# A change to a kernel

A Trainium2 kernel in raw Bass. Each change is traced through the code before it is run; then its result is given, and at the end why.

## The inputs

From the reference program:

~~~python
kernel_name = 'mk_prb_d4_jaxref_r8_68fd24'
~~~

The reference program's inputs, by name, type and shape:

~~~text
L0_attn_x: float32 [1, 1024, 256]
L0_attn_wq: float32 [256, 256]
L0_attn_wk: float32 [256, 256]
L0_attn_wv: float32 [256, 256]
L0_attn_wo: float32 [256, 256]
L0_attn_fq1_w: float32 [16, 16]
L0_attn_fq1_b: float32 [16]
L0_attn_fq2_w: float32 [16, 16]
L0_attn_fq2_b: float32 [16]
L0_attn_fk1_w: float32 [16, 16]
L0_attn_fk1_b: float32 [16]
L0_attn_fk2_w: float32 [16, 16]
L0_attn_fk2_b: float32 [16]
L0_attn_norm_w: float32 [16]
L0_ffn_gate_cp: float32 [2033]
L0_ffn_up_cp: float32 [2033]
L0_ffn_down_cp: float32 [2033]
L1_attn_wq: float32 [256, 2048]
L1_attn_wk: float32 [256, 2048]
L1_attn_wv: float32 [256, 2048]
L1_attn_wo: float32 [2048, 256]
L1_ffn_gate_w: float32 [256, 7]
L1_ffn_expert_bias: float32 [7]
L1_ffn_shared_w1: float32 [1, 256, 256]
L1_ffn_shared_w2: float32 [1, 128, 256]
L1_ffn_routed_w1: float32 [7, 256, 256]
L1_ffn_routed_w2: float32 [7, 128, 256]
L2_attn_Wi: float32 [256, 256]
L2_attn_Wf: float32 [256, 256]
L2_attn_Wg: float32 [256, 256]
L2_attn_Wo: float32 [256, 256]
L2_attn_g_norm_weight: float32 [256]
L2_ffn_weight: float32 [256, 256]
L2_ffn_bias: float32 [256]
L3_attn_W_in: float32 [256, 256]
L3_attn_b_in: float32 [256]
L3_attn_W_gx: float32 [8, 32, 16]
L3_attn_b_gx: float32 [8, 16]
L3_attn_W_ga: float32 [8, 32, 16]
L3_attn_b_ga: float32 [8, 16]
L3_attn_a_real: float32 [128]
L3_attn_a_imag: float32 [128]
L3_attn_W_out: float32 [256, 256]
L3_attn_b_out: float32 [256]
L3_ffn_w_gate_up: float32 [2048, 256]
L3_ffn_w_proj: float32 [256, 1024]
~~~

## The kernel

This version passes the check below. Parts that the changes do not touch are left out, as marked.

~~~python
import numpy as np
from contextlib import ExitStack
import concourse.bass as bass
from concourse import mybir
F32 = mybir.dt.float32
F32R = mybir.dt.float32r
BF16 = mybir.dt.bfloat16
U8 = mybir.dt.uint8
I32 = mybir.dt.int32
ALU = mybir.AluOpType
ACT = mybir.ActivationFunctionType
AX = mybir.AxisListType
P = 128
T, D = 1024, 256
NT = T // P
KD = D // P
BW = 512
NB = T // BW
TPB = BW // P
EPS = 1e-5
H0, DK0 = 16, 16
HG = P // DK0
I0 = 1024
NI = I0 // P
N_CTRL = int(I0 * D / 128.9)
SPB = I0 * D // P
WIN = 5
POW = 4
SPR = WIN * POW
H1, DH = 16, 128
WINDOW = 128
SC1 = float(DH) ** -0.5
ER = 7
E1 = ER + 1
CAP = T // ER
ROUNDS, REST = CAP // 8, CAP % 8
assert ROUNDS % 2 == 0 and REST and ROUNDS // 2 < H1
PAD = -4.0
TAKEN = -2.0
CH = 64
NCH = T // CH
GRP = 64
ROUND = 1.5 * 2.0 ** 23
TWO_PI = float(np.float32(6.2831845))
TINY = 2.0 ** -100
TERN = (2 * I0 * D + D * I0) // P
TG = TERN // GRP
# ... lines 48 to 50 left out
ARENA, ZONE = 22000, 17500
ALL = slice(None)
C_ID, C_CAUSAL, C_BD, C_WIN, C_ONE = 0, 128, 256, 384, 640
C_PAR = 768
C_COS = 770
A_Q, A_K, A_V, A_O = 0, 512, 1024, 1536
A_BD = 2048
A_COL = A_BD + 4 * P
A_END = A_COL + 5
R_LB, R_END = 0, D
B_W, B_LW, B_GW = 0, 4 * KD * D, 4 * KD * D + KD * D
B_GATE = B_GW + KD
B_BIAS = B_GATE + KD * ER
B_END = B_BIAS + 1
D_IN, D_OUT, D_BD, D_COL = 0, KD * D, 2 * KD * D, 2 * KD * D + 2 * KD * 64
D_END = D_COL + 6
def build(nc, dram, out):
    ctx = ExitStack()
    with ctx:
        def sb(name, cols, dt=F32, parts=P):
            return ctx.enter_context(nc.sbuf_tensor(name, [parts, cols], dt))
        def sem(name):
            return ctx.enter_context(nc.semaphore(name))
        x = sb("x", NT * D)[:, :].rearrange("p (t d) -> p t d", t=NT)
        xT = sb("xT", KD * T)[:, :].rearrange("p (k t) -> p k t", k=KD)
        const = sb("const", C_COS)[:, :]
        rows = sb("rows", R_END, parts=1)[:, :]
        lB = sb("lB", B_END)[:, :]
        lD = sb("lD", D_END)[:, :]
# ... lines 80 to 89 left out
        with nc.sbuf_tensor("arena0", [P, ARENA0], F32) as arena0:
            pass
        arena = sb("arena", ARENA)
        zone = sb("zone", ZONE)
        ps = [ctx.enter_context(nc.psum_tensor(f"bank{b}", [P, BW], F32))[:, :] for b in range(8)]
# ... lines 95 to 99 left out
        class Carve:
            def __init__(self, memory, at=0):
                self.memory, self.at = memory, at
            def cols(self, n):
                self.at += n
                assert self.at <= self.memory.shape[1], self.at
                return self.memory[:, self.at - n:self.at]
            def grid(self, a, n):
                return self.cols(a * n).rearrange("p (a n) -> p a n", a=a)
        def parts(pair):
            return [t.bitcast(F32R) for t in pair]
        bank_full = [sem(f"bank{b}_full") for b in range(8)]
        uses, counts, left_by, turn = [0] * 8, {}, [None] * 8, [0]
        class Group:
            pass
        def group(ready, bank=None):
            g, b = Group(), turn[0] % 8 if bank is None else bank
            turn[0] += bank is None
            uses[b] += 1
            counts[ready] = counts.get(ready, 0) + 1
            g.ps, g.full_sem, g.full = ps[b], bank_full[b], (bank_full[b], uses[b])
            g.ready_sem, g.ready, g.free = ready, (ready, counts[ready]), left_by[b]
            left_by[b] = g.ready
            return g
        def groups(ready, *shape):
            if not shape:
                return group(ready)
            return [groups(ready, *shape[1:]) for _ in range(shape[0])]
        def step(ins, done):
            ins.then_inc(done, 1)
            counts[done] = counts.get(done, 0) + 1
            return counts[done]
        x_loaded, const_loaded, spline_loaded, mask_loaded = (
            sem("x_loaded"), sem("const_loaded"), sem("spline_loaded"), sem("mask_loaded"))
        lA_loaded, lB_loaded, lD_loaded, rows_loaded, raw_loaded = (
            sem("lA_loaded"), sem("lB_loaded"), sem("lD_loaded"), sem("rows_loaded"), sem("raw_loaded"))
        dve_done, act_done, pool_done = sem("dve_done"), sem("act_done"), sem("pool_done")
        ln_var, ln_inv, xn_ready, xT_ready, x_added = (
            sem("ln_var"), sem("ln_inv"), sem("xn_ready"), sem("xT_ready"), sem("x_added"))
        spl_x, spl_first, spl_done = sem("spl_x"), sem("spl_first"), sem("spl_done")
        raw0_ready, v0_ready, f2_ready, f1_ready = (
# ... lines 141 to 150 left out
        aff_ready, score_ready, wsel_ready, wcol_ready, topk = (
            sem("aff_ready"), sem("score_ready"), sem("wsel_ready"), sem("wcol_ready"), sem("topk"))
        rope_half, qk_ready, v1_ready, smax_ready, exp_done, rinv_ready, prob_ready, pT_ready, oT1_ready = (
            sem("rope_half"), sem("qk_ready"), sem("v1_ready"), sem("smax_ready"), sem("exp_done"),
            sem("rinv_ready"), sem("prob_ready"), sem("pT_ready"), sem("oT1_ready"))
        w1e_loaded, w2e_loaded = [sem("w1e_loaded0"), sem("w1e_loaded1")], [sem("w2e_loaded0"), sem("w2e_loaded1")]
        esilu_ready, ehid_ready = sem("esilu_ready"), sem("ehid_ready")
# ... lines 158 to 192 left out
        V = [m.cols(SPB) for _ in range(3)]
# ... lines 194 to 212 left out
        def by_group(t):
            return t.rearrange("p (g e) -> p g e", e=GRP)
        def tern_part(n):
            return by_group(w16[:, n * I0:(n + 1) * I0])
        def tern_group(what, n):
            gn = I0 // GRP
            return tern_s[:, what * TG + n * gn:what * TG + (n + 1) * gn].unsqueeze(2).to_broadcast([P, gn, GRP])
        m, z = Carve(arena), Carve(zone)
        xn1 = m.grid(NT, D)
# ... lines 222 to 225 left out
        wv2 = [z.grid(KD, 2 * DH) for _ in range(2)]
        wo2p = [z.cols(D) for _ in range(2)]
        xT1 = [z.grid(KD, T) for _ in range(2)]
        qT1, kT1, v1 = m.cols(T), m.cols(T), m.grid(NT, 2 * DH)
# ... lines 230 to 232 left out
        pT1 = m.cols(NT * 2 * P).rearrange("p (t s q) -> p t s q", t=NT, s=2)
        oT1 = [z.cols(T) for _ in range(2)]
        rsum, rinv, nmax = m.cols(NT), m.cols(NT), m.cols(NT)
        aff, affT = m.grid(NT, ER), m.cols(T)[0:ER, :]
        beats = m.cols(ER * NT * ER).rearrange("p (o t e) -> p o t e", o=ER, t=NT)
# ... lines 238 to 278 left out
        for c in range(NT):
            g_s0.append(groups(st_ready, 4))
            g_gu0.append([(group(silu_ready), group(hid_ready)) for _ in range(NB)])
            g_kv0.append(group(kv_read) if c < NT - 1 else None)
            g_o0.append(group(osq_ready))
        g_down0 = groups(x_added, NT // 2)
        g_oT0 = groups(oT_ready, NB, KD)
        g_wo0 = groups(x_added, NT // 2)
        g_xT[1] = groups(xT_ready, NB, KD)
        g_affT = [group(affT_ready, 3 + b) for b in range(NB)]
        g_aff = group(aff_ready, 5)
        g_sT = [group(topk, 6 + b) for b in range(NB)]
        HEAD0 = dict(uses=list(uses), added=counts[x_added], left=list(left_by))
        PER_HEAD = [0, 0, 2, 2, 2, 2, 3, 3]
        for b in range(8):
            uses[b] += PER_HEAD[b] * H1
        counts[x_added] += 4 * H1
        WSEL = dict(uses=uses[0])
        uses[0] += 1
        EXP0 = dict(uses=list(uses), added=counts[x_added])
        for b in range(8):
            uses[b] += 2 * (E1 // 2)
        counts[x_added] += E1 * 4
        LAST_ADDS = [4 * a + 2 * b + j for b in range(NB) for a in range(2) for j in range(2)]
        left_by = [(x_added, counts[x_added] - 7 + LAST_ADDS.index(b)) for b in range(8)]
        turn[0] = 0
        g_xT[2], g_gate2 = [None] * NB, [[[None] * NB for _ in range(KD)] for _ in range(3)]
# ... lines 306 to 311 left out
        g_bwT = group(bwT_ready)
        g_ffn2 = groups(x_added, NT // 2)
        g_wT3 = groups(wT3_ready, TERN // (8 * P))
        g_ms2 = group(ms2_ready)
        g_wo2 = groups(x_added, NT // 2)
        g_xT[3] = groups(xT_ready, NB, KD)
        g_xh3 = groups(xh_ready, NB, KD)
        g_gate3 = groups(gate3_ready, 2, NB)
        FIRST, SUMS = [(turn[0] + n) % 8 for n in range(4)], [(turn[0] + 4 + n) % 8 for n in range(4)]
        g_gu3 = [[(group(silu_ready, FIRST[2 * b]), group(hid_ready, FIRST[2 * b + 1])) for b in range(NB)] for _ in range(NI)]
        g_out3 = [group(x_added, b) for b in FIRST]
        g_ms3 = group(ms3_ready, FIRST[0])
        g_down3 = [group(x_added, b) for b in SUMS]
        block = ctx.enter_context(nc.Block())
        @block.sync
        def _(sp):
# ... lines 328 to 335 left out
            sp.dma_start(lD, dram["lD"]).then_inc(lD_loaded, 16)
            sp.wait_ge(x_added, HEAD0["added"])
            sp.dma_start(wqk, dram["qk"][0]).then_inc(wqk_loaded, 16)
            sp.dma_start(cosT, dram["cossin"][:, 0:T]).then_inc(cs_loaded, 16)
# ... lines 340 to 345 left out
            def next_weights(h):
                sp.wait_ge(wqk_split, h + 1)
                sp.dma_start(wqk, dram["qk"][h + 1]).then_inc(wqk_loaded, 16)
                sp.wait_ge(wo_split, h + 1)
                sp.dma_start(wo1, dram["wo"][h + 1]).then_inc(wo_loaded, 16)
# ... lines 351 to 371 left out
        def _(pe):
            def reuse(g):
                if g.free:
                    pe.wait_ge(*g.free)
            def turn_xn(layer, xn, b):
                for k in range(KD):
                    g = g_xT[layer][b][k]
                    reuse(g)
                    for tt in range(TPB):
                        t = b * TPB + tt
                        pe.wait_ge(xn_ready, NT * layer + t + 1)
                        last = pe.transpose(g.ps[:, tt * P:(tt + 1) * P], xn[:, t, k * P:(k + 1) * P], ident)
                    last.then_inc(g.full_sem, 1)
            def wide(g, weight, act, b):
                reuse(g)
                for k in range(KD):
                    last = pe.matmul(g.ps, weight(k), act[:, k, b * BW:(b + 1) * BW], start=(k == 0), stop=(k == KD - 1))
                last.then_inc(g.full_sem, 1)
            def tall(g, p, terms):
                reuse(g)
                for tt in range(2):
                    ops = terms(2 * p + tt)
                    for n, (lhs, rhs) in enumerate(ops):
                        last = pe.matmul(g.ps[:, tt * D:(tt + 1) * D], lhs, rhs, start=(n == 0), stop=(n == len(ops) - 1))
                last.then_inc(g.full_sem, 1)
            def tok(t):
                return slice(t * P, (t + 1) * P)
            def split_product(dst, terms, open_end=False):
                for n, ((lhi, llo), (rhi, rlo)) in enumerate(terms):
                    pe.matmul(dst, lhi, rhi, start=(n == 0), stop=False)
                    pe.matmul(dst, lhi, rlo, start=False, stop=False)
                    last = pe.matmul(dst, llo, rhi, start=False, stop=(n == len(terms) - 1 and not open_end))
                return last
            def cut(pair, *at):
                return [t[at] for t in pair]
            pe.wait_ge(spline_loaded, 48)
            for w in range(3):
# ... lines 409 to 443 left out
            for c in range(NT):
# ... lines 445 to 470 left out
                for j in range(4):
                    pe.wait_ge(*g_s0[c][j].ready)
                    for a in range(4):
                        half, par = divmod(a, 2)
                        h = half * HG + 2 * j + par
                        last = pe.matmul(g.ps[:, h * DK0:(h + 1) * DK0], st0[c % 2][:, j, a, :], v0[:, c, h * DK0:(h + 1) * DK0],
                                         start=(c == 0 and j == 0 and a == 0), stop=(j == 3 and a == 3), skip_group_check=True)
                last.then_inc(g.full_sem, 1)
            pe.wait_ge(*g_spl[2][-1][1].ready)
# ... lines 480 to 497 left out
                g = g_affT[b]
                reuse(g)
                for k in range(KD):
                    last = pe.matmul(g.ps[0:ER, :], lB[:, B_GATE + k * ER:B_GATE + (k + 1) * ER], xT[:, k, b * BW:(b + 1) * BW],
                                     start=(k == 0), stop=(k == KD - 1))
                last.then_inc(g.full_sem, 1)
            def project_qk(h, j, pair=None):
                mm, b = 1 - j % 2, j // 2
                if j == 0:
                    pe.wait_ge(wqk_split, h + 1)
                if j < 2 and pair is not None:
                    pe.wait_ge(v1_ready, pair * 4 + (3 + j))
                elif j >= 2 or not isinstance(h, int):
                    pe.wait_ge(rope_half, h * 4 + (j - 1))
                split_product(ps[j % 2], [(cut(parts(wqk2), ALL, tok(mm * KD + k)), cut(parts(xT1), ALL, k, slice(b * BW, (b + 1) * BW)))
                                          for k in range(KD)]).then_inc(qk_full, 1)
            def project_v(pair, p):
                if p == 0:
                    pe.wait_ge(wv_split, pair + 1)
                if p < 2:
                    pe.wait_ge(rope_half, pair * 8 + (3 + p))
                else:
                    pe.wait_ge(v1_ready, pair * 4 + (p - 1))
                for tt in range(2):
                    last = split_product(ps[p % 2][:, tt * D:(tt + 1) * D], [(cut(parts(xT1), ALL, k, tok(2 * p + tt)), cut(parts(wv2), ALL, k))
                                                                             for k in range(KD)])
                last.then_inc(v_full, 1)
            def scores(h, gs):
                for g in gs:
                    pe.wait_ge(qk_ready, h * 4 + (2 if g < 2 else 4))
                    if g >= 2:
                        pe.wait_ge(smax_ready, h * 4 + (g - 1))
                    for tt in range(2):
                        t = 2 * g + tt
                        lo = P if t == 0 else 0
                        last = pe.matmul(ps[2 + g % 2][:, tt * 2 * P + lo:(tt + 1) * 2 * P], qT1[:, tok(t)],
                                         kT1[:, t * P - P + lo:t * P + P], start=True, stop=True)
                    last.then_inc(bank_full[2 + g % 2], 1)
            def turn_probs(h, g):
                pe.wait_ge(exp_done, h * 4 + (g + 1))
                if g >= 2:
                    pe.wait_ge(pT_ready, h * 4 + (g - 1))
                for tt in range(2):
                    for s in range(2):
                        t = 2 * g + tt
                        if t or s:
                            last = pe.transpose(ps[4 + g % 2][:, tok(2 * tt + s)], S1[:, t, tok(s)], ident)
                last.then_inc(bank_full[4 + g % 2], 1)
            def weigh_values(h, pair, c, g):
                mine = slice(c * DH, (c + 1) * DH)
                pe.wait_ge(pT_ready, h * 4 + (g + 1))
                if g % 2 == 0:
                    pe.wait_ge(x_added, h * 4 + (HEAD0["added"] - 1 + g // 2))
                if g == 0:
                    pe.wait_ge(v1_ready, pair * 4 + 4)
                for tt in range(2):
                    t = 2 * g + tt
                    if t:
                        pe.matmul(ps[6 + g // 2][:, tok(t % TPB)], v1[:, t - 1, mine], pT1[:, t, 0, :], start=True, stop=False)
                    last = pe.matmul(ps[6 + g // 2][:, tok(t % TPB)], v1[:, t, mine], pT1[:, t, 1, :], start=(t == 0), stop=True)
                if g % 2:
                    last.then_inc(bank_full[6 + g // 2], 1)
            def project_out(h, p):
                if p == 0:
                    pe.wait_ge(wo_split, h + 1)
                pe.wait_ge(oT1_ready, h * 2 + (p // 2 + 1))
                if p == 1:
                    pe.wait_ge(oT1_ready, h * 2 + 2)
                if p >= 2:
                    pe.wait_ge(x_added, h * 4 + (HEAD0["added"] + p - 1))
                for tt in range(2):
                    last = split_product(ps[6 + p % 2][:, tt * D:(tt + 1) * D], [(cut(parts(oT1), ALL, tok(2 * p + tt)), parts(wo2p))])
                last.then_inc(bank_full[6 + p % 2], 1)
            def head(pair, c, more=True, more_v=True):
                h, next_pair = pair * 2 + c, None if c else pair
                if more:
                    project_qk(h + 1, 0, next_pair)
                scores(h, [2])
                if more:
                    project_qk(h + 1, 1, next_pair)
                scores(h, [3])
                turn_probs(h, 0)
                turn_probs(h, 1)
                if more:
                    project_qk(h + 1, 2)
                weigh_values(h, pair, c, 0)
                turn_probs(h, 2)
                if more:
                    project_qk(h + 1, 3)
                weigh_values(h, pair, c, 1)
                turn_probs(h, 3)
                weigh_values(h, pair, c, 2)
                weigh_values(h, pair, c, 3)
                if c and more_v:
                    project_v(pair + 1, 0)
                if more:
                    scores(h + 1, [0, 1])
                for p in range(NT // 2):
                    project_out(h, p)
                    if c and more_v and p < NT // 2 - 1:
                        project_v(pair + 1, p + 1)
            pe.wait_ge(*g_xT[1][NB - 1][KD - 1].ready)
            for left in HEAD0["left"][0:2]:
                pe.wait_ge(*left)
            for j in range(4):
# ... lines 603 to 611 left out
            for b in range(NB):
# ... lines 613 to 616 left out
                last.then_inc(g.full_sem, 1)
            for left in HEAD0["left"]:
                pe.wait_ge(*left)
            scores(0, [0, 1])
# ... lines 621 to 625 left out
            pe.wait_ge(wsel_ready, 1)
            pe.wait_ge(x_added, EXP0["added"])
            for t in range(NT):
                last = pe.transpose(ps[0][:, t * ER:(t + 1) * ER], wT1[:, tok(t)], ident[0:ER, 0:ER])
            last.then_inc(bank_full[0], 1)
            pe.wait_ge(wcol_ready, 1)
            with pe.Fori(0, E1 // 2) as i:
                for a in range(2):
                    pe.wait_ge(w1e_split[a], i + 1)
                    for j in range(4):
                        b, n = divmod(j, 2)
                        pe.wait_ge(x_added, i * 8 + (EXP0["added"] + 4 * a + j - 7))
                        split_product(ps[4 * a + j], [(cut(parts(w1e2[a]), ALL, tok(k * KD + n)), cut(parts(xT1), ALL, k, slice(b * BW, (b + 1) * BW)))
                                                      for k in range(KD)]).then_inc(bank_full[4 * a + j], 1)
                for a in range(2):
                    pe.wait_ge(w2e_split[a], i + 1)
                    for j in range(4):
                        pe.wait_ge(ehid_ready, i * 4 + (2 * a + j // 2 + 1))
                        for tt in range(2):
                            last = split_product(ps[4 * a + j][:, tt * D:(tt + 1) * D], [(cut(parts(ehid2), ALL, a, tok(2 * j + tt)), parts(w2e2[a]))])
                        last.then_inc(bank_full[4 * a + j], 1)
            def gate2(n, half, b):
                base = B_W + (1, 0, 2)[n] * KD * D + half * P
                wide(g_gate2[n][half][b], lambda k: lB[:, base + k * D:base + k * D + P], xT, b)
# ... lines 650 to 714 left out
            def hidden_of(q):
                for b in range(NB):
                    for n, g in enumerate(g_gu3[q][b]):
                        reuse(g)
                        for k in range(KD):
                            weight = gu_T[:, k, n * I0 + q * P:n * I0 + (q + 1) * P].bitcast(F32R)
                            for m, part in enumerate(parts(xT3)):
                                last = pe.matmul(g.ps, weight, part[:, k, b * BW:(b + 1) * BW], start=(k == 0 and m == 0), stop=(k == KD - 1 and m == 1))
                        last.then_inc(g.full_sem, 1)
# ... lines 724 to 742 left out
            for k, (part, ready) in enumerate(((hre, hre3_ready), (him, h3_ready))):
                pe.wait_ge(ready, 1)
                for p, g in enumerate(g_out3):
                    if k == 0:
                        reuse(g)
                    for tt in range(2):
                        last = pe.matmul(g.ps[:, tt * D:(tt + 1) * D], part[:, tok(2 * p + tt)], lD[:, D_OUT + k * D:D_OUT + (k + 1) * D],
                                         start=(k == 0 and tt == 0), stop=(k == 1 and tt == 1), skip_group_check=True)
                    if k == 1:
                        last.then_inc(g.full_sem, 1)
# ... lines 753 to 760 left out
        def _(act):
            act.dma_start(const, dram["const"]).then_inc(const_loaded, 16)
            act.dma_start(rows, dram["rows"]).then_inc(rows_loaded, 16)
            def keep_xT(layer, blocks=range(NB)):
                for b in blocks:
                    for k in range(KD):
                        g = g_xT[layer][b][k]
                        act.wait_ge(*g.full)
                        act.activation(xT[:, k, b * BW:(b + 1) * BW], g.ps, ACT.Copy).then_inc(g.ready_sem, 1)
# ... lines 770 to 791 left out
            for mm in range(4):
                for b in range(NB):
# ... lines 794 to 798 left out
                    if mm < KD:
                        act.activation(f2s[:, n % 2, :], g.ps, ACT.Identity, scale=DK0 ** -0.5, bias=small[:, 8:9]).then_inc(g.ready_sem, 1)
                    else:
                        act.activation(f2s[:, n % 2, :], g.ps, ACT.Identity, bias=lA[:, A_COL + 3:A_COL + 4]).then_inc(g.ready_sem, 1)
            for p in range(NT // 2):
# ... lines 804 to 829 left out
                for k in range(KD):
                    g = g_oT0[b][k]
                    act.wait_ge(*g.full)
                    act.activation(oT0[:, k, b * BW:(b + 1) * BW], g.ps, ACT.Copy, scale=lA[:, A_COL + 4:A_COL + 5]).then_inc(g.ready_sem, 1)
            for b in range(NB):
                for k in range(KD):
                    g, at = g_xT[1][b][k], slice(b * BW, (b + 1) * BW)
                    act.wait_ge(*g.full)
                    act.activation(xT1[0][:, k, at].bitcast(F32R), g.ps, ACT.Copy).then_inc(xT_hi, 1)
                    act.activation(xT[:, k, at], g.ps, ACT.Copy).then_inc(xT1_kept, 1)
            def round_wv(pair):
                act.wait_ge(wv_loaded, pair * 16 + 16)
                if not isinstance(pair, int):
                    act.wait_ge(v_full, pair * 4)
                act.activation(wv2[0].bitcast(F32R), wv1.rearrange("p (k c) -> p k c", k=KD), ACT.Copy).then_inc(wv_hi, 1)
            def keep_v(pair):
                for p in range(NT // 2):
                    act.wait_ge(v_full, pair * 4 + (p + 1))
                    act.activation(v1[:, 2 * p:2 * p + 2, :], ps[p % 2].rearrange("p (t d) -> p t d", t=2), ACT.Copy).then_inc(v1_ready, 1)
            def keep_pT(h, g):
                act.wait_ge(bank_full[4 + g % 2], h * 2 + (HEAD0["uses"][4 + g % 2] + g // 2 + 1))
                if g == 0:
                    act.activation(pT1[:, 0, 1, :], ps[4][:, P:2 * P], ACT.Copy)
                    act.activation(pT1[:, 1, :, :], ps[4][:, 2 * P:4 * P].rearrange("p (s q) -> p s q", s=2), ACT.Copy).then_inc(pT_ready, 1)
                else:
                    act.activation(pT1[:, 2 * g:2 * g + 2, :, :], ps[4 + g % 2].rearrange("p (t s q) -> p t s q", t=2, s=2), ACT.Copy).then_inc(pT_ready, 1)
            def keep_oT(h, b):
                act.wait_ge(bank_full[6 + b], h * 3 + (HEAD0["uses"][6 + b] + 1))
                act.activation(oT1[0][:, b * BW:(b + 1) * BW].bitcast(F32R), ps[6 + b], ACT.Copy).then_inc(oT1_hi, 1)
            def keep_raw(h, j):
                act.wait_ge(qk_full, h * 4 + (j + 1))
                if not isinstance(h, int):
                    act.wait_ge(qk_ready, h * 4 + (j - 3))
                act.activation(qraw[:, j, :], ps[j % 2], ACT.Copy).then_inc(raw_kept, 1)
            def round_wqk(h):
                act.wait_ge(wqk_loaded, h * 16 + 16)
                if not isinstance(h, int) or h:
                    act.wait_ge(qk_full, h * 4)
                act.activation(wqk2[0].bitcast(F32R), wqk, ACT.Copy).then_inc(wqk_hi, 1)
            def round_wo(h):
                act.wait_ge(wo_loaded, h * 16 + 16)
                act.wait_ge(bank_full[7], h * 3 + HEAD0["uses"][7])
                act.activation(wo2p[0].bitcast(F32R), wo1, ACT.Copy).then_inc(wo_hi, 1)
            def head(pair, c, more=True, more_v=True):
                h = pair * 2 + c
                for g in range(4):
                    act.wait_ge(smax_ready, h * 4 + (g + 1))
                    for t in (2 * g, 2 * g + 1):
                        lo = P if t == 0 else 0
                        last = act.activation(S1[:, t, lo:], S1[:, t, lo:], ACT.Exp, scale=-1.0, bias=nmax[:, t:t + 1], accum_out=rsum[:, t:t + 1])
                    last.then_inc(exp_done, 1)
                    if more and g >= 2:
                        keep_raw(h + 1, g - 2)
                keep_pT(h, 0)
                keep_pT(h, 1)
                round_wo(h)
                if more_v and not c:
                    round_wv(pair + 1)
                if more:
                    keep_raw(h + 1, 2)
                keep_pT(h, 2)
                if more:
                    keep_raw(h + 1, 3)
                keep_oT(h, 0)
                keep_pT(h, 3)
                keep_oT(h, 1)
                if more_v:
                    round_wqk(h + 2)
                    if c:
                        keep_v(pair + 1)
# ... lines 900 to 904 left out
            for j in range(4):
                keep_raw(0, j)
            round_wqk(1)
            keep_v(0)
# ... lines 909 to 913 left out
            with act.Fori(0, E1 // 2) as i:
                for a in range(2):
                    act.wait_ge(w1e_loaded[a], i * 16 + 16)
                    act.wait_ge(bank_full[4 * a + 3], i * 2 + EXP0["uses"][4 * a + 3])
                    act.activation(w1e2[a][0].bitcast(F32R), w1e[a], ACT.Copy).then_inc(w1e_hi[a], 1)
                for a in range(2):
                    act.wait_ge(w2e_loaded[a], i * 16 + 16)
                    act.activation(w2e2[a][0].bitcast(F32R), w2e[a], ACT.Copy).then_inc(w2e_hi[a], 1)
                for a in range(2):
                    for b in range(NB):
                        act.wait_ge(bank_full[4 * a + 2 * b + 1], i * 2 + (EXP0["uses"][4 * a + 2 * b + 1] + 1))
                        act.activation(esilu[:, a, b * BW:(b + 1) * BW], ps[4 * a + 2 * b + 1], ACT.Silu).then_inc(esilu_ready, 1)
                    for b in range(NB):
# ... lines 927 to 944 left out
            for n, g in enumerate(g_wT3):
                act.wait_ge(*g.full)
                ps16 = g.ps.bitcast(BF16)
                if n < 4:
                    act.activation(gu_T[:, :, n * BW:(n + 1) * BW].bitcast(F32R), ps16.rearrange("p (k r) -> p k r", k=KD), ACT.Copy).then_inc(g.ready_sem, 1)
                else:
                    act.activation(pr_T[:, :, (n - 4) * P:(n - 3) * P].bitcast(F32R), ps16.rearrange("p (q d) -> p q d", q=NI), ACT.Copy).then_inc(g.ready_sem, 1)
            act.wait_ge(*g_ms2.ready)
# ... lines 953 to 971 left out
            def silu_of(q):
                for b in range(NB):
                    n = q * NB + b
                    g = g_gu3[q][b][0]
                    act.wait_ge(*g.full)
                    if n >= 2:
                        act.wait_ge(hid_ready, NI * NB + n - 1)
                    act.activation(silu3[:, n % 2, :], g.ps, ACT.Silu).then_inc(g.ready_sem, 1)
            def keep_hidden(q):
                for b in range(NB):
                    n = q * NB + b
                    act.wait_ge(*g_gu3[q][b][1].ready)
                    if n >= 2:
                        act.wait_ge(hsq_ready, n)
                    act.activation(hsq3[:, n % 2, :], hid3[:, n % 4, :], ACT.Square)
                    if q >= 3:
                        act.wait_ge(hid3_used, q - 2)
                    act.activation(hid3p[0][:, q % 3, b * BW:(b + 1) * BW].bitcast(F32R), hid3[:, n % 4, :], ACT.Copy).then_inc(hid3_hi, 1)
# ... lines 990 to 1025 left out
        def _(dve):
            def chain(ins):
                dve.wait_ge(dve_done, step(ins, dve_done))
            def after(k):
                dve.wait_ge(dve_done, k)
            def measure(tiles):
                for t in tiles:
                    step(dve.bn_stats(stats[:, t, :], x[:, t, :]), dve_done)
            def normalise(layer, xn, b):
                after(counts[dve_done])
                for t in range(b * TPB, (b + 1) * TPB):
                    k = step(dve.bn_aggr(mv[:, t, :], stats[:, t, :]), dve_done)
                after(k)
                inv = slice(b * TPB, (b + 1) * TPB)
                dve.tensor_scalar(lnw[:, inv], mv[:, inv, 1], EPS, None, ALU.add).then_inc(ln_var, 1)
                dve.wait_ge(ln_inv, NB * layer + b + 2)
                for t in range(b * TPB, (b + 1) * TPB):
                    dve.tensor_scalar(xn[:, t, :], x[:, t, :], mv[:, t, 0:1], lnw[:, t:t + 1], ALU.subtract, ALU.mult).then_inc(xn_ready, 1)
            def add_pair(g, p):
                dve.wait_ge(*g.full)
                dve.tensor_tensor(x[:, 2 * p:2 * p + 2, :], x[:, 2 * p:2 * p + 2, :],
                                  g.ps.rearrange("p (t d) -> p t d", t=2), ALU.add).then_inc(g.ready_sem, 1)
            def x_is(value):
                dve.wait_ge(x_added, value)
            dve.wait_ge(spline_loaded, 48)
            for c in range(SPB // BW):
                at = slice(c * BW, (c + 1) * BW)
                dve.tensor_tensor(win[0:3 * SPR, at], win[0:3 * SPR, at], phase[0:3 * SPR, at], ALU.mult).then_inc(spl_x, 1)
            def second_cubics(w):
                for c in range(SPB // BW):
                    g = g_spl[w][c][1]
                    dve.wait_ge(*g.full)
                    dve.wait_ge(*g_spl[w][c][0].ready)
                    dve.copy_predicated(V[w][:, c * BW:(c + 1) * BW], smask[:, w // 2, c * BW:(c + 1) * BW], g.ps).then_inc(g.ready_sem, 1)
# ... lines 1060 to 1100 left out
            def sums_of_squares(c):
                dve.wait_ge(*g_o0[c].ready)
                dve.tensor_reduce(oss[:, 0, c * H0:(c + 1) * H0], osq[:, c % 2, :].rearrange("p (h e) -> p h e", e=DK0),
                                  AX.X, ALU.add).then_inc(oms_ready, 1)
# ... lines 1105 to 1160 left out
            def hold():
                dve.sem_inc(held, 1)
            def take_eight(r):
                dve.wait_ge(topk, r * 2 + NB)
                hold()
                dve.max(top8, sT[:, 0:T]).then_inc(topk, 1)
                dve.wait_ge(topk, r * 2 + (NB + 1))
                hold()
                dve.match_replace(sT[:, 0:T], top8, sT[:, 0:T], TAKEN).then_inc(topk, 1)
            def rotate(h, j):
                dst_b = j // 2
                at = slice(dst_b * BW, (dst_b + 1) * BW)
                dve.wait_ge(raw_kept, h * 4 + (j + 1))
                if not isinstance(h, int):
                    dve.wait_ge(qk_ready, h * 4 + (j - 3))
                dve.tensor_tensor(qsin[0:64, j, :], ps[j % 2][64:128, :], sinT[64:128, at], ALU.mult)
                dve.tensor_tensor(qsin[64:128, j, :], ps[j % 2][0:64, :], sinT[0:64, at], ALU.mult).then_inc(rope_half, 1)
            def row_max(h, g):
                dve.wait_ge(bank_full[2 + g % 2], h * 2 + (HEAD0["uses"][2 + g % 2] + g // 2 + 1))
                hold()
                for tt in range(2):
                    t = 2 * g + tt
                    lo = P if t == 0 else 0
                    last = dve.tensor_tensor_reduce(S1[:, t, lo:], ps[2 + g % 2][:, tt * 2 * P + lo:(tt + 1) * 2 * P], winmask[:, lo:],
                                                    -SC1, 3.0e38, ALU.add, ALU.min, nmax[:, t:t + 1])
                last.then_inc(smax_ready, 1)
            def rest_of_oT(h, b):
                dve.wait_ge(oT1_hi, h * 2 + (b + 1))
                at = slice(b * BW, (b + 1) * BW)
                dve.tensor_tensor(oT1[1][:, at].bitcast(F32R), ps[6 + b], oT1[0][:, at], ALU.subtract).then_inc(oT1_ready, 1)
            def add_head(h, p):
                dve.wait_ge(bank_full[6 + p % 2], h * 3 + (HEAD0["uses"][6 + p % 2] + 2 + p // 2))
                dve.wait_ge(x_added, h * 4 + (HEAD0["added"] + p - 3))
                for tt in range(2):
                    t = 2 * p + tt
                    last = dve.scalar_tensor_tensor(out=x[:, t, :], in0=ps[6 + p % 2][:, tt * D:(tt + 1) * D], scalar=rinv[:, t:t + 1],
                                                    in1=x[:, t, :], op0=ALU.mult, op1=ALU.add)
                last.then_inc(x_added, 1)
            def weigh_tokens():
                dve.wait_ge(topk, NB + 2 * ROUNDS)
                chain(dve.max(top8, sT[:, 0:T]))
                chain(dve.memset(top8[:, REST:], PAD))
                step(dve.match_replace(sT, top8, sT, TAKEN), dve_done)
                chain(dve.tensor_scalar(sT0, sT0, 0.0, None, ALU.max))
                dve.scalar_tensor_tensor(out=wT1, in0=sT[:, 0:T], scalar=TAKEN, in1=sT0, op0=ALU.is_equal, op1=ALU.mult).then_inc(wsel_ready, 1)
            def head(h, more, choose):
                for g in range(4):
                    row_max(h, g)
                if not more:
                    weigh_tokens()
                if more:
                    rotate(h + 1, 0)
                    rotate(h + 1, 1)
                if choose:
                    take_eight(h * 2)
                if more:
                    rotate(h + 1, 2)
                    rotate(h + 1, 3)
                dve.wait_ge(exp_done, h * 4 + 4)
                dve.reciprocal(rinv, rsum).then_inc(rinv_ready, 1)
                for b in range(NB):
                    rest_of_oT(h, b)
                if choose:
                    take_eight(h * 2 + 1)
                dve.wait_ge(rinv_ready, h + 1)
                for p in range(4):
                    add_head(h, p)
            dve.wait_ge(cs_loaded, 32)
            for j in range(4):
                rotate(0, j)
            dve.memset(beats, 0.0).then_inc(beats_clear, 1)
            dve.wait_ge(*g_aff.full)
# ... lines 1233 to 1258 left out
            chain(dve.memset(wcol, 1.0))
            dve.wait_ge(bank_full[0], WSEL["uses"] + 1)
            dve.tensor_copy(wcol[:, 0:ER, :], ps[0][:, 0:NT * ER].rearrange("p (t e) -> p e t", t=NT)).then_inc(wcol_ready, 1)
            dve.wait_ge(wcol_ready, 1)
            def hidden_pair(i):
                for a in range(2):
                    for b in range(NB):
                        dve.wait_ge(bank_full[4 * a + 2 * b], i * 2 + (EXP0["uses"][4 * a + 2 * b] + 1))
                        dve.wait_ge(esilu_ready, i * 4 + (2 * a + b + 1))
                        dve.tensor_tensor(ehid[:, a, b * BW:(b + 1) * BW], ps[4 * a + 2 * b], esilu[:, a, b * BW:(b + 1) * BW], ALU.mult).then_inc(eprod_ready, 1)
                    for b in range(NB):
                        at = slice(b * BW, (b + 1) * BW)
                        dve.wait_ge(ehid_hi, i * 4 + (2 * a + b + 1))
                        dve.tensor_tensor(ehid2[1][:, a, at].bitcast(F32R), ehid[:, a, at], ehid2[0][:, a, at], ALU.subtract).then_inc(ehid_ready, 1)
            def add_expert(i, a, j, before):
                dve.wait_ge(bank_full[4 * a + j], i * 2 + (EXP0["uses"][4 * a + j] + 2))
                dve.wait_ge(x_added, before)
                for tt in range(2):
                    t = 2 * j + tt
                    last = dve.scalar_tensor_tensor(out=x[:, t, :], in0=ps[4 * a + j][:, tt * D:(tt + 1) * D], scalar=wcol[:, i * 2 + a, t:t + 1],
                                                    in1=x[:, t, :], op0=ALU.mult, op1=ALU.add)
                last.then_inc(x_added, 1)
            with dve.Fori(0, E1 // 2 - 1) as i:
                hidden_pair(i)
                for a in range(2):
                    for j in range(4):
                        add_expert(i, a, j, i * 8 + (EXP0["added"] + 4 * a + j - 3))
            hidden_pair(E1 // 2 - 1)
            for n, bank in enumerate(LAST_ADDS):
                a, j = divmod(bank, 4)
                add_expert(E1 // 2 - 1, a, j, EXP0["added"] + 4 * E1 - 8 + (n - 1 if a else 0))
                if a:
                    x_is(EXP0["added"] + 4 * E1 - 7 + n)
                    measure((2 * j, 2 * j + 1))
                if n % 4 == 3:
# ... lines 1294 to 1319 left out
            def add_scaled(g, p, scale):
                dve.wait_ge(*g.full)
                for tt in range(2):
                    t = 2 * p + tt
                    last = dve.scalar_tensor_tensor(out=x[:, t, :], in0=g.ps[:, tt * D:(tt + 1) * D], scalar=scale[:, t:t + 1], in1=x[:, t, :],
                                                    op0=ALU.mult, op1=ALU.add)
                last.then_inc(g.ready_sem, 1)
            def rest_of_xT3(b):
                for k in range(KD):
                    g, at = g_xT[3][b][k], slice(b * BW, (b + 1) * BW)
                    dve.wait_ge(xT_hi, NB * KD + KD * b + k + 1)
                    dve.tensor_tensor(xT3[1][:, k, at].bitcast(F32R), g.ps, xT3[0][:, k, at], ALU.subtract).then_inc(g.ready_sem, 1)
# ... lines 1332 to 1340 left out
            def rest_of_hidden(q):
                for b in range(NB):
                    n = q * NB + b
                    at = slice(b * BW, (b + 1) * BW)
                    dve.wait_ge(hid3_hi, n + 1)
                    dve.tensor_tensor(hid3p[1][:, q % 3, at].bitcast(F32R), hid3[:, n % 4, :], hid3p[0][:, q % 3, at], ALU.subtract).then_inc(hid3_split, 1)
            def hidden(q):
                for b in range(NB):
                    n = q * NB + b
                    g1, g = g_gu3[q][b]
                    dve.wait_ge(*g.full)
                    dve.wait_ge(*g1.ready)
                    if n >= 4:
                        dve.wait_ge(hid3_split, n - 3)
                    dve.tensor_tensor(hid3[:, n % 4, :], g.ps, silu3[:, n % 2, :], ALU.mult).then_inc(g.ready_sem, 1)
                if q:
                    rest_of_hidden(q - 1)
            def whole(dst, src):
                return dve.tensor_scalar(dst, src, ROUND, ROUND, ALU.add, ALU.subtract)
            rest_of_xT3(1)
            xr, xi, gx, ga, mag, msq, tau, theta = c3[0:8]
# ... lines 1362 to 1437 left out
        def _(pool):
            def chain(ins):
                pool.wait_ge(pool_done, step(ins, pool_done))
            def inverse_deviations(layer):
                for b in range(NB):
                    pool.wait_ge(ln_var, NB * layer + b + 1)
                    pool.tensor_tensor(lnw[:, b * TPB:(b + 1) * TPB], lnw[:, b * TPB:(b + 1) * TPB], minus_half, ALU.pow).then_inc(ln_inv, 1)
# ... lines 1445 to 1452 left out
                chain(pool.tensor_tensor(t0, t0, w, ALU.subtract))
                pool.tensor_tensor(w, w, t0, ALU.add).then_inc(tern_ready, 1)
                pool.wait_ge(tern_ready, n + 1)
            def rest(pair, whole):
                return pool.tensor_tensor(pair[1].bitcast(F32R), whole, pair[0], ALU.subtract)
            def turn_qk(h, js):
                for j in js:
                    at = slice((j // 2) * BW, (j // 2 + 1) * BW)
                    pool.wait_ge(raw_kept, h * 4 + (j + 1))
                    pool.tensor_tensor(qraw[:, j, :], qraw[:, j, :], cosT[:, at], ALU.mult).then_inc(cos_done, 1)
                    pool.wait_ge(cos_done, h * 4 + (j + 1))
                    pool.wait_ge(rope_half, h * 4 + (j + 1))
                    pool.tensor_tensor((kT1, qT1)[j % 2][:, at], qraw[:, j, :], qsin[:, j, :], ALU.add).then_inc(qk_ready, 1)
            def rest_of_wqk(h):
                pool.wait_ge(wqk_hi, h + 1)
                rest(wqk2, wqk).then_inc(wqk_split, 1)
            def rest_of_wv(pair):
                pool.wait_ge(wv_hi, pair + 1)
                rest(wv2, wv1.rearrange("p (k c) -> p k c", k=KD)).then_inc(wv_split, 1)
            def rest_of_wo(h):
                pool.wait_ge(wo_hi, h + 1)
                rest(wo2p, wo1).then_inc(wo_split, 1)
            inverse_deviations(1)
            pool.wait_ge(cs_loaded, 32)
            rest_of_wqk(0)
# ... lines 1478 to 1480 left out
            def beside_head(h):
                turn_qk(h + 1, (0, 1))
                rest_of_wo(h)
                turn_qk(h + 1, (2, 3))
# ... lines 1485 to 1525 left out
def halves(w):
    k, n = w.shape
    return w.reshape(k // P, P, n).transpose(1, 0, 2).reshape(P, -1)
def spline_plan():
    n = I0 * D
    t = np.linspace(0.0, N_CTRL - 1.0, n, dtype=np.float64)
    seg = np.clip(np.floor(t).astype(np.int64), 0, N_CTRL - 2).reshape(SPB, P)
    first = seg[:, 0]
    past = (seg - first[:, None]).T
    assert past.min() == 0 and past.max() == 1
    points = np.clip(first[None, :] - 1 + np.arange(WIN)[:, None], 0, N_CTRL - 1)
    phi = t.reshape(SPB, P)[:, 0] - first
    delta = (N_CTRL - 1.0) / (n - 1)
    cubic = 0.5 * np.array([[0, -1, 2, -1], [2, 0, -5, 3], [0, 1, 4, -3], [0, 0, -1, 1]], np.float64)
    choose = [[1, 0, 0, 0], [1, 1, 0, 0], [1, 2, 1, 0], [1, 3, 3, 1]]
    basis = np.zeros((3 * SPR, 3, 2, P))
    for s in range(2):
        z = np.arange(P) * delta - s
        for k in range(4):
            for c in range(POW):
                row = sum(cubic[k, n_] * choose[n_][c] * z ** (n_ - c) for n_ in range(c, POW))
                for w in range(3):
                    basis[w * SPR + (k + s) * POW + c, w, s] = row
    return points, phi, past, basis
def kernel(**inputs):
    import concourse.bacc as bacc
# ... lines 1552 to 1558 left out
    for name, order in (("gate", order_gu), ("up", order_gu), ("down", order_dn)):
        cp = a[f"L0_ffn_{name}_cp"]
        win.append(np.repeat(cp[points[:, order]], POW, axis=0))
        phase.append(np.tile(phi[order][None] ** np.arange(POW)[:, None], (WIN, 1)))
# ... lines 1563 to 1575 left out
    cossin = np.concatenate([np.tile(np.cos(freq), (2, 1)), np.concatenate([np.sin(freq), -np.sin(freq)], 0)], 1).astype(f32)
    rst = np.tile((np.arange(T) % CH != 0).astype(f32), (P, 1))
# ... lines 1578 to 1583 left out
    lA += [np.tile(a[f"L0_attn_{c}"], HG)[:, None] for c in ("fq1_b", "fq2_b", "fk1_b", "fk2_b", "norm_w")]
# ... lines 1585 to 1592 left out
    bias3 = np.tile(a["L3_attn_b_out"], (P, 1))
# ... lines 1594 to 1616 left out
    dram = {k[3:]: nc.dram_tensor(k, v.shape, mybir.dt.from_np(v.dtype), kind="ExternalInput").ap()
            for k, v in arrays.items()}
    out = nc.dram_tensor("out", (NT, P, D), F32, kind="ExternalOutput").ap()
# ... lines 1620 to 1623 left out
~~~

## The check

Each version is built for the chip and then run in the instruction-level simulator with its race detector on. The run must end, and the outputs must be finite and agree with the reference within bounds. A version can fail by a data race, a semaphore race, a deadlock, NaN or inf, wrong values, a read of memory that it has not written, or a refusal by the build. The simulator fills memory that was never written with NaN and refuses most reads of bytes that still belong to an earlier tile. The race detector takes semaphore waits and drains, with what follows from them, as order. Queue order serves between TensorE's matmuls and transposes, except in the row-tile case below; on another engine it does not order a compute instruction's write after an earlier compute instruction's read, whatever the distance. It also counts as data races, when nothing orders them, two engines on one PSUM bank and 32-partition quadrant, reads included; two matmuls from different row tiles of one tiling mode into one bank and quadrant; and two Pool instructions in which different Q7 cores both read or both write the same 16 partitions, the cores being counted from each operand's start partition. A wait on an engine's compute instruction covers its earlier compute instructions. Most reads of SBUF or PSUM bytes last written under another tensor's name are refused, padding included.

## Change 1, to the kernel above

~~~diff
--- before.py
+++ after.py
@@ -289,7 +289,8 @@
         g_aff = group(aff_ready, 5)
         g_sT = [group(topk, 6 + b) for b in range(NB)]
         HEAD0 = dict(uses=list(uses), added=counts[x_added], left=list(left_by))
-        PER_HEAD = [0, 0, 2, 2, 2, 2, 3, 3]
+        PER_HEAD = [0, 0, 2, 2, 3, 3, 2, 2]
+        OUT1 = [6, 7, 4, 5]
         for b in range(8):
             uses[b] += PER_HEAD[b] * H1
         counts[x_added] += 4 * H1
@@ -535,7 +536,9 @@
                     last.then_inc(bank_full[2 + g % 2], 1)
             def turn_probs(h, g):
                 pe.wait_ge(exp_done, h * 4 + (g + 1))
-                if g >= 2:
+                if g < 2:
+                    pe.wait_ge(x_added, h * 4 + (HEAD0["added"] - 1 + g))
+                else:
                     pe.wait_ge(pT_ready, h * 4 + (g - 1))
                 for tt in range(2):
                     for s in range(2):
@@ -547,7 +550,7 @@
                 mine = slice(c * DH, (c + 1) * DH)
                 pe.wait_ge(pT_ready, h * 4 + (g + 1))
                 if g % 2 == 0:
-                    pe.wait_ge(x_added, h * 4 + (HEAD0["added"] - 1 + g // 2))
+                    pe.wait_ge(x_added, h * 4 + (HEAD0["added"] - 3 + g // 2))
                 if g == 0:
                     pe.wait_ge(v1_ready, pair * 4 + 4)
                 for tt in range(2):
@@ -560,14 +563,14 @@
             def project_out(h, p):
                 if p == 0:
                     pe.wait_ge(wo_split, h + 1)
-                pe.wait_ge(oT1_ready, h * 2 + (p // 2 + 1))
-                if p == 1:
+                if p < 2:
+                    pe.wait_ge(oT1_ready, h * 2 + (p + 1))
+                if p == 2:
                     pe.wait_ge(oT1_ready, h * 2 + 2)
-                if p >= 2:
-                    pe.wait_ge(x_added, h * 4 + (HEAD0["added"] + p - 1))
+                bank = OUT1[p]
                 for tt in range(2):
-                    last = split_product(ps[6 + p % 2][:, tt * D:(tt + 1) * D], [(cut(parts(oT1), ALL, tok(2 * p + tt)), parts(wo2p))])
-                last.then_inc(bank_full[6 + p % 2], 1)
+                    last = split_product(ps[bank][:, tt * D:(tt + 1) * D], [(cut(parts(oT1), ALL, tok(2 * p + tt)), parts(wo2p))])
+                last.then_inc(bank_full[bank], 1)
             def head(pair, c, more=True, more_v=True):
                 h, next_pair = pair * 2 + c, None if c else pair
                 if more:
@@ -847,14 +850,14 @@
                     act.wait_ge(v_full, pair * 4 + (p + 1))
                     act.activation(v1[:, 2 * p:2 * p + 2, :], ps[p % 2].rearrange("p (t d) -> p t d", t=2), ACT.Copy).then_inc(v1_ready, 1)
             def keep_pT(h, g):
-                act.wait_ge(bank_full[4 + g % 2], h * 2 + (HEAD0["uses"][4 + g % 2] + g // 2 + 1))
+                act.wait_ge(bank_full[4 + g % 2], h * 3 + (HEAD0["uses"][4 + g % 2] + g // 2 + 1))
                 if g == 0:
                     act.activation(pT1[:, 0, 1, :], ps[4][:, P:2 * P], ACT.Copy)
                     act.activation(pT1[:, 1, :, :], ps[4][:, 2 * P:4 * P].rearrange("p (s q) -> p s q", s=2), ACT.Copy).then_inc(pT_ready, 1)
                 else:
                     act.activation(pT1[:, 2 * g:2 * g + 2, :, :], ps[4 + g % 2].rearrange("p (t s q) -> p t s q", t=2, s=2), ACT.Copy).then_inc(pT_ready, 1)
             def keep_oT(h, b):
-                act.wait_ge(bank_full[6 + b], h * 3 + (HEAD0["uses"][6 + b] + 1))
+                act.wait_ge(bank_full[6 + b], h * 2 + (HEAD0["uses"][6 + b] + 1))
                 act.activation(oT1[0][:, b * BW:(b + 1) * BW].bitcast(F32R), ps[6 + b], ACT.Copy).then_inc(oT1_hi, 1)
             def keep_raw(h, j):
                 act.wait_ge(qk_full, h * 4 + (j + 1))
@@ -868,7 +871,7 @@
                 act.activation(wqk2[0].bitcast(F32R), wqk, ACT.Copy).then_inc(wqk_hi, 1)
             def round_wo(h):
                 act.wait_ge(wo_loaded, h * 16 + 16)
-                act.wait_ge(bank_full[7], h * 3 + HEAD0["uses"][7])
+                act.wait_ge(bank_full[5], h * 3 + HEAD0["uses"][5])
                 act.activation(wo2p[0].bitcast(F32R), wo1, ACT.Copy).then_inc(wo_hi, 1)
             def head(pair, c, more=True, more_v=True):
                 h = pair * 2 + c
@@ -878,8 +881,8 @@
                         lo = P if t == 0 else 0
                         last = act.activation(S1[:, t, lo:], S1[:, t, lo:], ACT.Exp, scale=-1.0, bias=nmax[:, t:t + 1], accum_out=rsum[:, t:t + 1])
                     last.then_inc(exp_done, 1)
-                    if more and g >= 2:
-                        keep_raw(h + 1, g - 2)
+                    if more and g in (1, 2):
+                        keep_raw(h + 1, g - 1)
                 keep_pT(h, 0)
                 keep_pT(h, 1)
                 round_wo(h)
@@ -1189,11 +1192,12 @@
                 at = slice(b * BW, (b + 1) * BW)
                 dve.tensor_tensor(oT1[1][:, at].bitcast(F32R), ps[6 + b], oT1[0][:, at], ALU.subtract).then_inc(oT1_ready, 1)
             def add_head(h, p):
-                dve.wait_ge(bank_full[6 + p % 2], h * 3 + (HEAD0["uses"][6 + p % 2] + 2 + p // 2))
+                bank = OUT1[p]
+                dve.wait_ge(bank_full[bank], h * PER_HEAD[bank] + (HEAD0["uses"][bank] + PER_HEAD[bank]))
                 dve.wait_ge(x_added, h * 4 + (HEAD0["added"] + p - 3))
                 for tt in range(2):
                     t = 2 * p + tt
-                    last = dve.scalar_tensor_tensor(out=x[:, t, :], in0=ps[6 + p % 2][:, tt * D:(tt + 1) * D], scalar=rinv[:, t:t + 1],
+                    last = dve.scalar_tensor_tensor(out=x[:, t, :], in0=ps[bank][:, tt * D:(tt + 1) * D], scalar=rinv[:, t:t + 1],
                                                     in1=x[:, t, :], op0=ALU.mult, op1=ALU.add)
                 last.then_inc(x_added, 1)
             def weigh_tokens():
@@ -1206,11 +1210,10 @@
             def head(h, more, choose):
                 for g in range(4):
                     row_max(h, g)
+                    if more and g in (1, 2):
+                        rotate(h + 1, g - 1)
                 if not more:
                     weigh_tokens()
-                if more:
-                    rotate(h + 1, 0)
-                    rotate(h + 1, 1)
                 if choose:
                     take_eight(h * 2)
                 if more:
@@ -1462,6 +1465,8 @@
                     pool.tensor_tensor(qraw[:, j, :], qraw[:, j, :], cosT[:, at], ALU.mult).then_inc(cos_done, 1)
                     pool.wait_ge(cos_done, h * 4 + (j + 1))
                     pool.wait_ge(rope_half, h * 4 + (j + 1))
+                    if j % 2 == 0 and not isinstance(h, int):
+                        pool.wait_ge(bank_full[2 + j // 2], h * 2 + HEAD0["uses"][2 + j // 2])
                     pool.tensor_tensor((kT1, qT1)[j % 2][:, at], qraw[:, j, :], qsin[:, j, :], ALU.add).then_inc(qk_ready, 1)
             def rest_of_wqk(h):
                 pool.wait_ge(wqk_hi, h + 1)
~~~

### Trace

1. The hunks, in order.
 - `PER_HEAD` becomes [0,0,2,2,3,3,2,2] and `OUT1 = [6,7,4,5]` is new: semaphore counts of banks 4 to 7.
 - `turn_probs`: for g<2 a new wait on `x_added`, banks 4 and 5.
 - `weigh_values`: the `x_added` threshold drops by 2, banks 6 and 7.
 - `project_out`: banks by `OUT1`, other `oT1_ready` waits, no `x_added` wait.
 - `keep_pT` and `keep_oT`: multipliers 3 and 2.
 - `round_wo`: `bank_full[5]`.
 - ACT `head`: `keep_raw(h+1, 0/1)` moves to after the exps of g=1 and g=2.
 - `add_head`: banks by `OUT1`, new count.
 - DVE `head`: `rotate(h+1, 0/1)` moves between row maxima.
 - `turn_qk`: new wait on `bank_full[2 + j//2]` before kT1 is written.

2. Counts per head. Bank 4: `turn_probs` g=0, g=2, then `project_out` p=2, giving 3. Bank 5: g=1, g=3, p=3, giving 3. Bank 6: `weigh_values` g=1, then p=0, giving 2. Bank 7: g=3, then p=1, giving 2. These match `PER_HEAD`. `keep_pT` g=2 waits h*3+U+2, right. `keep_oT` waits h*2+U+1, right. `add_head` waits (h+1)*PER_HEAD+U, the last use of each bank, right. The loop totals through `uses[b] += PER_HEAD[b]*H1` keep the expert counts right.

3. `x_added` thresholds, A = `HEAD0["added"]`. Adds run p=0..3 on banks 6, 7, 4, 5. Bank 4 in head h was last read by add p=2 of h-1, when x_added reaches A+4(h-1)+3 = A+4h-1. `turn_probs` g=0 waits A+4h-1 and g=1 waits A+4h; both fit. `weigh_values` on bank 6 needs A+4(h-1)+1 = A+4h-3: g=0 waits A-3, g=2 waits A-2 for bank 7. Both fit.

4. Within a head, p=0 overwrites bank 6, which `keep_oT(h,0)` and `rest_of_oT(h,0)` read. `project_out` p=0 waits oT1_ready h*2+1, after `rest_of_oT(h,0)`, which itself waited on oT1_hi. Bank 7, p=1 waits h*2+2. Operands: p=0 and p=1 read tokens 0..511, block 0; p=2 and p=3 read block 1, ready at h*2+2. Bank 4, p=2 overwrites probabilities g=2 that `keep_pT(h,2)` read; `weigh_values` g=3 waited pT_ready h*4+4, which covers both banks 4 and 5. Ordered.

5. `round_wo(h)` overwrites `wo2p[0]`, read by `project_out(h-1, 3)`. Its increment is bank 5's third in h-1, so the total is h*3+U; the wait asks that. But inside head h, bank 5 also has g=1 of head h, whose count is h*3+U+1, so the threshold is met earlier only by the right one. For `rest_of_wo`, `wo2p[1]` follows through wo_hi. The `oT1` writes: `keep_oT(h,0)` overwrites block 0 read by p=0,1 of h-1; those precede the head h matmuls on PE, whose completion it awaits. Good.

6. The moved `keep_raw(h+1,0)` follows exp g=1 and waits qk_full (h+1)*4+1 plus qk_ready (h+1)*4-3, i.e. h*4+1, so `qraw` j=0 has been consumed. PE order: `project_qk(h+1,0)`, scores 2, `project_qk(h+1,1)`, scores 3. `project_qk` j=0 waits wqk_split, and for c=0 v1_ready pair*4+3; for c=1 rope_half (h+1)*4-1, i.e. j=2 of head h.

7. DVE order: row_max 0, row_max 1, rotate 0, row_max 2, rotate 1, row_max 3. Does PE deadlock? rotate 0 needs raw_kept (h+1)*4+1, from ACT after exp g=1, which needs smax_ready h*4+2: already incremented before rotate 0. `project_qk(h+1,0)` needs nothing later from DVE in head h. scores g=2 waits smax_ready h*4+1, met. rotate 1 needs keep_raw 1 after exp g=2, needing smax h*4+3, before it. `project_qk` 1 is issued after scores 2 and has no need of row_max 3. scores 3 then waits smax h*4+2. No cycle so far.

8. Is c=0's v1_ready reachable? `keep_v(pair)` ran at the end of the previous head on ACT, before this head. For pair*4+4 (j=1), likewise.

9. Rotation writes `qsin[:, j, :]`, guarded by qk_ready h*4+(j-3) with the new h: old sum of j consumed. For j=0 in head h+1 that is h*4+1, j=0 of head h. Fine. The PSUM pair: `keep_raw` and `rotate` both read `ps[j%2]`; rotate waits raw_kept, so ACT has finished. `project_qk` j=2 overwrites bank 0 after rope_half of j=0. Fine.

10. Pool `turn_qk(h+1,(0,1))` writes kT1 block 0 and qT1 block 0. Previously the rotations came after all row_max on DVE, so rope_half implied row_max g=3, thus all scores of head h done. Now j=0 comes after row_max 1 only. Which scores of head h still read block 0? g=2 covers t=4,5: kT1 columns t*P-P = 384 up to 768, so block 0 columns 384..511 are read by g=2. g=3 covers t=6,7: kT1 640..1023, block 1. qT1 block 0 is read by g=0,1 only, as t=0..3.

11. The new wait, for j=0: `bank_full[2]` at (h+1)*2+U[2]. Bank 2 has g=0 and g=2 per head, so 2(h+1) means g=2 of head h finished. That closes kT1 block 0. j=1 writes qT1 block 0, in-order after on Pool, and g=1 precedes g=2 on PE; the wait covers earlier PE work. j=2 writes kT1 block 1 (512..1023): waits `bank_full[3]` (h+1)*2+U[3], g=3 of head h. j=3 follows. The integer guard: `turn_qk` for head 0 (integer) has no earlier scores. `beside_head(h)` uses h+1; if a peeled head has integer h, the wait is skipped. The calls are in omitted lines; in a loop h is an expression, as in `isinstance` guards elsewhere. If the last pair is peeled with integer h=14, `turn_qk(15,...)` is an integer and the wait is skipped, a possible race. Other guards such as `rotate(h+1)` and `keep_raw` use the same test with integers, and would lose their `qk_ready` guard there.

12. Does that peeled case carry order otherwise? rope_half 15*4+1 follows row_max 1 only. Scores g=2 of head 14 precede on PE `project_qk(15,1)`, but rotate(15,0) needs only `project_qk(15,0)`, issued before scores 2. So for an integer h+1 kT1 would race. `more_v=False` suggests the last pair is written apart: `head(pair, 0, more_v=False)` and `head(pair, 1, more=False, ...)`. With pair = H1//2-1 = 7, h = 14 is an int and h+1 = 15 an int, on all engines that peel. Pool's `beside_head` has no `more`, so Pool can loop once over 15 heads, with h+1 an expression; `rest_of_wo(15)` would then stand alone. DVE's `choose` also fits a loop plus peeled heads. Whether Pool's call is peeled is in left-out lines 1485 onwards; the printed shape favours a loop, which keeps the wait.

13. The DVE/ACT guards for a peeled integer head: `keep_raw` for h=15 skips the qk_ready wait. Formerly the write to `qraw[:, 0]` came after exp g=3; it now comes after exp g=1. The previous Pool reads are the additions of head 14; `scores(14,[0,1])` waited qk_ready 14*4+4 before row_max 0, so smax implies all four additions done. The same covers `qsin` in rotate. Closed on either reading.

14. Bank waits that might deadlock: `turn_probs(h,0)` waits x_added A+4h-1, the DVE adds of h-1, which precede row_max of h on DVE. exp_done implies smax, and that in turn those adds. Likewise `project_out` p=2 needs no x_added, as nothing from add lies on banks 4, 5 since. The first head: bank 4..7 prior users closed by `HEAD0["left"]` waits. `add_head` p=0 waits x_added A-3+4h, met.

15. The semaphore race side: `x_added` increments are all DVE's in this section; `bank_full` only PE's. After the loop, `EXP0` waits: expert matmul on bank 4a+j waits x_added EXP0+4a+j-7; before it `pe.wait_ge(x_added, EXP0["added"])` covers all adds. The row maxima write `S1[:, t]` for t=0..7 in head h; the earlier transposes of h-1 are not altered relative to row_max, and `scores` order stays.

16. Weighing: every bank count and buffer reuse traced closes. The riskiest new access is Pool's earlier kT1 block 0 write against scores g=2, closed by the `bank_full[2 + j // 2]` wait so long as `beside_head` runs with a loop register. The remaining doubt is a peeled Pool head, which would give a data race. The forecast is a pass.

Verdict before the run: it passes the check (chance of passing: 77 in 100).

### Result

The version failed with a data race.

~~~text
RaceCondition: Single-core race (core 0)
WRITE(arena) without proper synchronization with prior op READ(arena) which is PE instruction #2207, but this WRITE is only synchronized with PE instructions through #2206.
Prior Instruction I-1515 :  PE Matmult wait:S[smax_ready]>=57 out=[dt.float32@bank2_set:[[512, 128], [1, 256]]] in=[dt.float32@arena_set+6784:[[22000, 128], [1, 256]], dt.float32@arena_set+5888:[[22000, 128], [1, 128]]] start_tensor_calc=True stop_tensor_calc=True tile_size=(128, 128) tile_position=(0, 0) 
Current Instruction I-4779 :  PL TensorTensor wait:S[rope_half]>=61 out=[dt.float32@arena_set+6400:[[22000, 128], [1, 512]]] in=[dt.float32@arena_set:[[22000, 128], [1, 512]], dt.float32@arena_set+9472:[[22000, 128], [1, 512]]] op=AluOpType.add  update:S[qk_ready]++1
~~~

## Trying a fix

Steps 11 and 12 found it. `rope_half` 61 is 15*4+1 on the Pool write, so `turn_qk` got integer 15 and skipped its wait; `smax_ready` 57 on the PE read is head 14, g=2, reading kT1 from 6784 = 6400 + 384.

~~~diff
--- before.py
+++ after.py
@@ -1466,5 +1466,5 @@
                     pool.wait_ge(cos_done, h * 4 + (j + 1))
                     pool.wait_ge(rope_half, h * 4 + (j + 1))
-                    if j % 2 == 0 and not isinstance(h, int):
+                    if j % 2 == 0 and (not isinstance(h, int) or h):
                         pool.wait_ge(bank_full[2 + j // 2], h * 2 + HEAD0["uses"][2 + j // 2])
                     pool.tensor_tensor((kT1, qT1)[j % 2][:, at], qraw[:, j, :], qsin[:, j, :], ALU.add).then_inc(qk_ready, 1)
~~~

Integer head 15 now waits for `bank_full[2]` and `bank_full[3]` at 30 plus the `HEAD0` uses, the last scores of head 14, which need no addition of head 15. Only head 0 skips. A later race may have been hidden: the expert wait on `bank_full[4 * a + 3]` for bank 7 now covers `project_out` p=1 instead of p=3, which matters only if left-out carving shares columns. A pass is likely. Chance of passing: 85 in 100.

The patched version passed the check.

The pass confirms that the wait, now made for head 15 too, cures the fault: Pool's writes for head 15 now follow the scores of head 14 that read those columns, though the patched version was not run on a chip. The order in the loop is unchanged and nothing of the change is given up. The forecast's later race did not appear. `rotate` and `keep_raw` keep the same integer test; other waits order them in head 15.

## Why change 1 failed

The rule is the message's: a write needs synchronised order after another engine's earlier read. In the passing kernel `rotate(h + 1, 0)` stood after `row_max` 3, whose `bank_full[3]` wait covers all scores of the head. The Trainium skill's architecture page calls unsynchronised access by independent engines a real hazard, so a chip could take wrong kT1 values (not run).

The trace in hindsight. Step 12 went wrong. It named this exact race for an integer head 15, then weighed it away: "Pool can loop once over 15 heads, with h+1 an expression". That was assumed, since the lines with Pool's calls are left out. The printed code spoke against it: `round_wv(pair + 1)` runs only under `more_v`, and `rest_of_wv` waits `wv_hi` at `pair + 1`. A Pool body with that call would thus not serve the last pair, which points to a peeled pair with integer heads. The older guard `if not isinstance(h, int) or h:` in `round_wqk` provides for a nonzero integer h on ACT.

Step 11 rightly named the skipped wait and left open whether such a head exists; step 12 leaned the wrong way.

Step 13 misstates the old order: under `if more and g >= 2:` the call `keep_raw(h + 1, g - 2)` put the write to `qraw[:, 0]` after the exps of g=2, not g=3. It also misquotes a number: `scores` waits `h * 4 + (2 if g < 2 else 4)`, so for head 14 g=0,1 it is 58, not 60. Its conclusion survives, since 58 covers j=0 and j=1, while j=2 and j=3 follow `row_max` 3 on DVE and the exps of g=3 on ACT.

To carry over. When an added wait is guarded by `not isinstance(h, int)` as a stand-in for "not the first head", list every integer h that unrolled heads outside the loop pass in, and check the order in those heads without the wait.
